# Two causal attention layers with normalisation and top-two expert layers

A Trainium2 kernel in raw Bass, and a series of changes to it. Each change is traced through the code, then its result is given.

The kernel takes eight sequences of 512 tokens through normalisation, attention with one head, experts, attention with sixteen heads, and experts again, keeping the token state in `g.x_tok`. Each phase is a block in which the engines run their own instruction streams, mostly looping over sequences with the first and last bodies written out. Most matrix products use a high and a low part of each operand and three matmul passes; the scalar engine makes the high part and the vector engine the low part. In `experts` a sequence is 24 chunks, and `hidden`, `gate_bank`, `up_bank` and `act_gate` alternate between two buffers while `hidden_parts` cycles through three. Inside a phase, order between engines, and between most dependent instructions of one engine, comes from semaphores, most of which count up over the sequences of the phase.

## The inputs

The reference program's inputs, by name, type and shape:

~~~text
L0_attn_a_x: float32 [8, 512, 128]
L0_attn_a_w_q: float32 [128, 64]
L0_attn_a_w_k: float32 [128, 64]
L0_attn_a_w_v1: float32 [128, 64]
L0_attn_a_w_v2: float32 [64, 128]
L0_attn_b_Q: float32 [64, 128, 16]
L0_attn_b_K: float32 [64, 128, 16]
L0_attn_b_V: float32 [64, 128, 16]
L0_attn_b_W: float32 [128, 64, 16]
L0_ffn_Wg: float32 [8, 128]
L0_ffn_W1: float32 [8, 352, 128]
L0_ffn_W2: float32 [8, 352, 128]
L0_ffn_W3: float32 [8, 128, 352]
~~~

## The kernel

This version passes the check below. Parts that the changes do not touch are left out, as marked.

~~~python
import concourse.bass as bass
from concourse import mybir
from contextlib import ExitStack
F32 = mybir.dt.float32
F32R = mybir.dt.float32r
BF16 = mybir.dt.bfloat16
ALU = mybir.AluOpType
ACT = mybir.ActivationFunctionType
AX = mybir.AxisListType
P = 128
NB, T, D = 8, 512, 128
QT = T // P
KD = 64
NH = 16
NP = NH // 2
NE, EH = 8, 352
NC = 3
EC = NE * NC
LAST = EH - 2 * P
EHP = 2848
EPS = 1e-5
MASKED = -3.0e38
P_AT = [0, 128, 384, 768]
PT_AT = {0: 0, 1: 512, 3: 896, 2: 1024}
PT_BANKS = [((0,), 0, 512), ((1, 3), 512, 512), ((2,), 1024, 256)]
NPT = 1280
def live(b):
    return not isinstance(b, int) or 0 <= b < NB
def wait(eng, sem, value):
    if not isinstance(value, int) or value > 0:
        eng.wait_ge(sem, value)
def wait_apart(nc, dve, g, sem, value):
    wait(dve, sem, value)
    if not isinstance(value, int):
        nc.vector.memset(g.unused[:], 0.0)
def tokens(b):
    return bass.ds(b * T, T)
def tile(b, t):
    return b * QT + t
def three_passes(nc, out, st, mv, start, stop):
    nc.tensor.matmul(out, st[0], mv[0], start=start, stop=False)
    nc.tensor.matmul(out, st[0], mv[1], start=False, stop=False)
    return nc.tensor.matmul(out, st[1], mv[0], start=False, stop=stop)
class Shared:
    pass
def each_sequence(eng, body):
    body(0)
    with eng.Fori(1, NB) as b:
        body(b)
    body(NB)
class Norm:
    def __init__(self, nc, ctx, name, xn=None):
        sb = lambda n, s, d: ctx.enter_context(nc.sbuf_tensor(f"{name}_{n}", s, d))
        sem = lambda n: ctx.enter_context(nc.semaphore(f"{name}_{n}"))
        self.stats = sb("stats", [P, QT, 6], F32)
        self.mv = sb("mv", [P, QT, 2], F32)
        self.veps = sb("veps", [P, QT], F32)
        self.rstd = sb("rstd", [P, QT], F32)
        self.xn = sb("xn", [P, T], F32) if xn is None else xn
        self.stats_done = sem("stats_done")
        self.mv_done = sem("mv_done")
        self.veps_done = sem("veps_done")
        self.rstd_done = sem("rstd_done")
        self.xn_done = sem("xn_done")
        self.xnt_full = sem("xnt_full")
        self.hi_done = sem("hi_done")
        self.lo_done = sem("lo_done")
def norm_stats(nc, dve, g, n, b):
    for t in range(QT):
        nc.vector.bn_stats(n.stats[:, t, :], g.x_tok[:, tile(b, t), :]).then_inc(n.stats_done, 1)
    wait(dve, n.rstd_done, b)
    wait_apart(nc, dve, g, n.stats_done, b * QT + QT)
    for t in range(QT):
        nc.vector.bn_aggr(n.mv[:, t, :], n.stats[:, t, :]).then_inc(n.mv_done, 1)
def norm_rstd(nc, pool, g, n, b):
    wait(pool, n.xn_done, b * QT)
    pool.wait_ge(n.mv_done, b * QT + QT)
    nc.gpsimd.tensor_tensor(n.veps[:], n.mv[:, :, 1], g.eps[:], ALU.add).then_inc(n.veps_done, 1)
    pool.wait_ge(n.veps_done, b + 1)
    nc.gpsimd.tensor_tensor(n.rstd[:], n.veps[:], g.minus_half[:], ALU.pow).then_inc(n.rstd_done, 1)
def norm_apply(nc, dve, g, n, b):
    dve.wait_ge(n.rstd_done, b + 1)
    dve.wait_ge(n.mv_done, b * QT + QT)
    wait(dve, n.xnt_full, b)
    for t in range(QT):
        nc.vector.tensor_scalar(n.xn[:, t * D:t * D + D], g.x_tok[:, tile(b, t), :], n.mv[:, t, 0:1], n.rstd[:, t:t + 1],
# ... lines 87 to 92 left out
def norm_hi(nc, act, g, n, b, bank):
    act.wait_ge(n.xnt_full, b + 1)
    nc.scalar.activation(g.xn_hi[:, tokens(b)], bank[:], ACT.Copy).then_inc(n.hi_done, 1)
def norm_lo(nc, dve, g, n, b, bank):
    dve.wait_ge(n.hi_done, b + 1)
    nc.vector.tensor_tensor(g.xn_lo[:, tokens(b)], bank[:], g.xn_hi[:, tokens(b)].bitcast(F32),
                            ALU.subtract).then_inc(n.lo_done, 1)
def prepare(nc, g, ins):
    x, w_q, w_k, w_v1, w_v2, Q, K, V, W, Wg, W1, W2, W3 = ins
    with ExitStack() as ctx:
        sb = lambda n, s, d: ctx.enter_context(nc.sbuf_tensor(n, s, d))
        pb = lambda n: ctx.enter_context(nc.psum_tensor(n, [P, 512], F32))
        sem = lambda n: ctx.enter_context(nc.semaphore(n))
# ... lines 106 to 114 left out
        bank = [pb(f"prep_bank{i}") for i in range(4)]
        x_in = [sem(f"x_in{b}") for b in range(NB)]
        a_in = sem("a_in")
        wg_in = sem("wg_in")
        f_in = [sem(f"f_in{i}") for i in range(3)]
        b_in = [sem(f"b_in{i}") for i in range(4)]
        zeroed = sem("zeroed")
        consts = sem("consts")
        direct_hi = sem("direct_hi")
        direct_lo = sem("direct_lo")
# ... lines 125 to 154 left out
        def _(sp):
            for b in range(NB):
                sp.dma_start(g.x_tok[:, b * QT:b * QT + QT, :],
                             x[b].rearrange("(t p) d -> p t d", p=P)).then_inc(x_in[b], 16)
                if b == 0:
                    for k in range(2):
                        sp.dma_start(a_raw[:, 0, k * KD:k * KD + KD], w_q).then_inc(a_in, 16)
                        sp.dma_start(a_raw[:, 1, k * KD:k * KD + KD], w_k).then_inc(a_in, 16)
                    sp.dma_start(a_raw[:, 2, 0:KD], w_v1).then_inc(a_in, 16)
                    sp.dma_start(v2_raw[:], w_v2).then_inc(a_in, 16)
            sp.dma_start(wg_raw[:], Wg).then_inc(wg_in, 16)
            for i, w in enumerate((W1, W2)):
                flat = w.rearrange("e h d -> (e h) d").rearrange("(j p) d -> p j d", p=P)
                sp.dma_start(f_raw[i][:, 0:NE * EH].rearrange("p (j d) -> p j d", d=D), flat).then_inc(f_in[i], 16)
            for i, w in enumerate((Q, K, V)):
                sp.dma_start(qkv_raw[i][:], w.rearrange("q d h -> d q h")).then_inc(b_in[i], 16)
            sp.dma_start(qkv_raw[3][:], W).then_inc(b_in[3], 16)
            sp.wait_ge(turned, 7)
            sp.dma_start(w3_raw[:, 0:NE * EH].rearrange("p (e h) -> p e h", e=NE),
                         W3.rearrange("e d h -> d e h")).then_inc(f_in[2], 16)
        @block.gpsimd
        def _(pool):
            nc.gpsimd.memset(g.ident[:], 0.0).then_inc(zeroed, 1)
            nc.gpsimd.memset(g.ident_bf[:], 0.0).then_inc(zeroed, 1)
            nc.gpsimd.memset(g.mask[:], 0.0).then_inc(zeroed, 1)
            nc.gpsimd.memset(g.earlier[:], 0.0).then_inc(zeroed, 1)
            nc.gpsimd.memset(g.minus_half[:], -0.5).then_inc(consts, 1)
            nc.gpsimd.memset(g.eps[:], EPS).then_inc(consts, 1)
            for part in g.wg:
                nc.gpsimd.memset(part[:].bitcast(F32), 0.0).then_inc(consts, 1)
            nc.gpsimd.memset(w3_raw[:, NE * EH:EHP], 0.0).then_inc(consts, 1)
            for part in g.w1 + g.w2:
                nc.gpsimd.memset(part[:, NE * EH:EHP].bitcast(F32), 0.0).then_inc(consts, 1)
            pool.wait_ge(zeroed, 4)
            for idn in (g.ident, g.ident_bf):
                nc.gpsimd.affine_select(out=idn[:], in_=idn[:], compare_op=ALU.not_equal, fill=1.0, base=0,
                                        pattern=[[-1, P]], channel_multiplier=1).then_inc(consts, 1)
            nc.gpsimd.affine_select(out=g.mask[:], in_=g.mask[:], compare_op=ALU.is_ge, fill=MASKED, base=0,
                                    pattern=[[-1, P]], channel_multiplier=1).then_inc(consts, 1)
            nc.gpsimd.affine_select(out=g.earlier[:], in_=g.earlier[:], compare_op=ALU.is_ge, fill=1.0, base=0,
                                    pattern=[[-1, NE], [1, NE]], channel_multiplier=0).then_inc(consts, 1)
            pool.wait_ge(consts, 13)
            with pool.Fori(0, NB) as b:
                norm_rstd(nc, pool, g, n, b)
        @block.vector
        def _(dve):
            dve.wait_ge(consts, 13)
            for i in range(4):
                raw, scale, hi, lo, loaded, count = direct[i]
                dve.wait_ge(direct_hi, i + 1)
                nc.vector.scalar_tensor_tensor(lo, raw, scale, hi.bitcast(F32), ALU.mult,
                                               ALU.subtract).then_inc(direct_lo, 1)
            for b in range(NB):
                dve.wait_ge(x_in[b], 16)
            norm_stats(nc, dve, g, n, 0)
            norm_apply(nc, dve, g, n, 0)
            with dve.Fori(1, NB) as b:
                norm_stats(nc, dve, g, n, b)
                norm_lo(nc, dve, g, n, b - 1, norm_bank[0])
                norm_apply(nc, dve, g, n, b)
            norm_lo(nc, dve, g, n, NB - 1, norm_bank[0])
            dve.wait_ge(b_in[3], 16)
            nc.vector.tensor_scalar(w_perm[:].rearrange("p (h v) -> p h v", h=NH), qkv_raw[3][:].rearrange("p v h -> p h v"), 1.0 / NH, None,
                                    ALU.mult).then_inc(perm_done, 1)
            for i in range(4, len(direct)):
                raw, scale, hi, lo, loaded, count = direct[i]
                dve.wait_ge(direct_hi, i + 1)
                nc.vector.scalar_tensor_tensor(lo, raw, scale, hi.bitcast(F32), ALU.mult,
                                               ALU.subtract).then_inc(direct_lo, 1)
            for i, (tiles, loaded, count, hi, lo) in enumerate(groups):
                dve.wait_ge(turned_hi, i + 1)
                nc.vector.tensor_tensor(lo, bank[i % 4][:, 0:len(tiles) * tiles[0][2]], hi.bitcast(F32),
                                        ALU.subtract).then_inc(turned_lo, 1)
        @block.scalar
        def _(act):
            act.wait_ge(consts, 13)
            for i in range(4):
                raw, scale, hi, lo, loaded, count = direct[i]
                act.wait_ge(loaded, count)
                nc.scalar.activation(hi, raw, ACT.Copy, scale=scale).then_inc(direct_hi, 1)
            with act.Fori(0, NB) as b:
                norm_hi(nc, act, g, n, b, norm_bank[0])
            for i in range(4, len(direct)):
                raw, scale, hi, lo, loaded, count = direct[i]
                act.wait_ge(loaded, count)
                nc.scalar.activation(hi, raw, ACT.Copy, scale=scale).then_inc(direct_hi, 1)
            for i, (tiles, loaded, count, hi, lo) in enumerate(groups):
                act.wait_ge(turned, i + 1)
                nc.scalar.activation(hi, bank[i % 4][:, 0:len(tiles) * tiles[0][2]], ACT.Copy).then_inc(turned_hi, 1)
        @block.tensor
        def _(pe):
            pe.wait_ge(consts, 13)
            norm_transpose(nc, pe, g, n, 0, norm_bank[0])
            with pe.Fori(1, NB) as b:
                pe.wait_ge(n.lo_done, b)
                norm_transpose(nc, pe, g, n, b, norm_bank[0])
            for i, (tiles, loaded, count, hi, lo) in enumerate(groups):
                pe.wait_ge(loaded, count)
                wait(pe, turned_lo, i - 3)
                for k, (src, ident, width) in enumerate(tiles):
                    last = nc.tensor.transpose(bank[i % 4][:, k * width:k * width + width], src, ident)
                last.then_inc(turned, 1)
class Head:
    def __init__(self, nc, ctx, name, g, probs, v_cols):
        sb = lambda n, s, d: ctx.enter_context(nc.sbuf_tensor(f"{name}_{n}", s, d))
        pb = lambda n: ctx.enter_context(nc.psum_tensor(f"{name}_{n}", [P, 512], F32))
        sem = lambda n: ctx.enter_context(nc.semaphore(f"{name}_{n}"))
        self.ident, self.ident_bf, self.mask = g.ident, g.ident_bf, g.mask
        self.probs = [sb(f"probs{i}", [P, NPT], F32) for i in range(probs)]
        self.pt = (sb("pt_hi", [P, NPT], F32R), sb("pt_lo", [P, NPT], F32R))
        self.neg_max = sb("neg_max", [P, QT], F32)
        self.sums = sb("sums", [P, QT], F32)
        self.recip = sb("recip", [P, QT], F32)
        self.v = sb("v", [P, v_cols], F32R)
        self.y = sb("y", [P, T], F32)
        self.y_parts = (sb("y_hi", [P, T], F32R), sb("y_lo", [P, T], F32R))
# ... lines 271 to 301 left out
def head_transpose(nc, pe, hd, u, probs, r, n):
    pe.wait_ge(hd.probs_done, u * QT + QT)
    for k, (key_tiles, at, width) in enumerate(PT_BANKS):
        wait(pe, hd.ring_lo, r + k - 2)
        for j in key_tiles:
            for i in range(j, QT):
# ... lines 308 to 326 left out
def head_exp(nc, act, hd, u, probs):
    wait(act, hd.recip_done, u)
    for i in range(QT):
        act.wait_ge(hd.max_done, u * QT + i + 1)
# ... lines 331 to 333 left out
def head_recip(nc, dve, hd, u):
    dve.wait_ge(hd.exp_done, u * QT + QT)
    wait(dve, hd.probs_done, u * QT)
    nc.vector.reciprocal(hd.recip[:], hd.sums[:]).then_inc(hd.recip_done, 1)
def head_probs(nc, pool, hd, u, probs):
    pool.wait_ge(hd.recip_done, u + 1)
    for i in range(QT):
        part = probs[:, P_AT[i]:P_AT[i] + (i + 1) * P]
        nc.gpsimd.tensor_tensor(part, part, hd.recip[:, i:i + 1].to_broadcast([P, (i + 1) * P]),
                                ALU.mult).then_inc(hd.probs_done, 1)
def head_pv(nc, pe, hd, u, r_end, v_at):
    pe.wait_ge(hd.ring_lo, r_end)
    wait(pe, hd.y_done, u)
    for j in range(QT):
        v = hd.v[:, v_at(j):v_at(j) + 2 * KD]
# ... lines 349 to 352 left out
def head_low(nc, act, hd, u, row, split):
    act.wait_ge(hd.pv_full, u + 1)
    wait(act, hd.y_lo_done, split)
    nc.scalar.activation(hd.y[row:row + KD, :], hd.pv_bank[KD:P, :], ACT.Copy).then_inc(hd.low_done, 1)
def head_y(nc, dve, hd, u, row):
# ... lines 358 to 377 left out
def attention_a(nc, g):
    RA = 6
    with ExitStack() as ctx:
        hd = Head(nc, ctx, "a", g, 1, QT * 2 * KD)
        sb = lambda n, s, d: ctx.enter_context(nc.sbuf_tensor(n, s, d))
# ... lines 383 to 387 left out
        block = ctx.enter_context(nc.Block())
        def steps(eng, body):
            for b in range(4):
                body(b)
# ... lines 392 to 398 left out
        def _(sp):
            load_x_cur(sp, g, hd, 0)
            with sp.Fori(1, NB) as b:
                sp.wait_ge(hd.filled, t_at(b - 1) + 4)
                load_x_cur(sp, g, hd, b)
        @block.gpsimd
        def _(pool):
            def body(b):
                if live(b):
                    head_probs(nc, pool, hd, b, hd.probs[0])
                if live(b - 3):
                    norm_rstd(nc, pool, g, n, b - 3)
            steps(pool, body)
        @block.tensor
        def _(pe):
            def body(b):
                if live(b - 4):
                    norm_transpose(nc, pe, g, n, b - 4, hd.aux_bank)
                if live(b - 3):
                    pe.wait_ge(hd.y_lo_done, b - 2)
                    wait(pe, hd.z_done, b - 3)
                    three_passes(nc, hd.z_bank[:], [w[:] for w in g.a_wv2], [y[0:KD, :] for y in hd.y_parts],
                                 True, True).then_inc(hd.z_full, 1)
                if live(b - 2):
                    head_pv(nc, pe, hd, b - 2, t_at(b - 2) + 4, lambda j: j * 2 * KD)
                if live(b - 1):
                    r = t_at(b - 1)
                    head_transpose(nc, pe, hd, b - 1, hd.probs[0], r, 2)
                    pe.wait_ge(hd.ring_lo, r + 1)
                    pe.wait_ge(hd.x_cur_in, b * 32)
                    for t in range(QT):
                        last = three_passes(nc, hd.ring[2][:, t * KD:t * KD + KD],
                                            [x[:, t * P:t * P + P] for x in hd.x_cur],
                                            [g.a_wv1[0][:], g.a_wv1[1][:]], True, True)
                    last.then_inc(hd.filled, 1)
                if live(b):
                    for k, w in enumerate((g.a_wq, g.a_wk)):
                        wait(pe, hd.ring_lo, b * RA + k - 2)
                        three_passes(nc, hd.ring[k][:], [w[0][:], w[1][:]],
                                     [x[:, tokens(b)] for x in (g.xn_hi, g.xn_lo)], True,
                                     True).then_inc(hd.filled, 1)
                if live(b - 3):
                    wait(pe, n.lo_done, b - 3)
                    output_transpose(nc, pe, hd, b - 3)
                if live(b):
                    pe.wait_ge(hd.ring_lo, b * RA + 2)
                    for i in range(QT):
                        wait(pe, hd.exp_done, b * QT + i - 1)
                        keys = (i + 1) * P
                        for part in range(2):
                            nc.tensor.matmul(hd.s_bank[i % 2][:, 0:keys], q_stack[:, i * P:i * P + P],
                                             k_twice[part][:, 0:keys], start=(part == 0), stop=False)
                        head_mask(nc, hd, i).then_inc(hd.s_full, 1)
            steps(pe, body)
        @block.scalar
        def _(act):
            def body(b):
                if live(b - 4):
                    norm_hi(nc, act, g, n, b - 4, hd.aux_bank)
                if live(b - 2):
                    head_low(nc, act, hd, b - 2, 0, b - 2)
                if live(b - 1):
                    head_transposed_hi(nc, act, hd, t_at(b - 1), 2)
                    split_hi(nc, act, hd, t_at(b - 1) + 3, 2, v_parts[0], v_bank)
                if live(b):
                    split_hi(nc, act, hd, b * RA, 0, q_stack[:])
                    split_hi(nc, act, hd, b * RA + 1, 1, k_twice[0][:])
                if live(b - 3):
                    output_copy(nc, act, hd, b - 3)
                if live(b - 2):
                    act.wait_ge(hd.y_done, b - 1)
                    nc.scalar.activation(hd.y_parts[0][0:KD, :], hd.y[0:KD, :], ACT.Copy).then_inc(hd.y_hi_done, 1)
                if live(b):
                    head_exp(nc, act, hd, b, hd.probs[0])
            steps(act, body)
        @block.vector
        def _(dve):
            def body(b):
                if live(b - 4):
                    norm_lo(nc, dve, g, n, b - 4, hd.aux_bank)
                if live(b - 2):
                    head_y(nc, dve, hd, b - 2, 0)
                if live(b - 1):
                    head_transposed_lo(nc, dve, hd, t_at(b - 1), 2)
                    split_lo(nc, dve, hd, t_at(b - 1) + 3, 2, v_parts[1], v_parts[0], v_bank)
                if live(b):
                    dve.wait_ge(hd.ring_hi, b * RA + 1)
                    nc.vector.tensor_tensor(q_stack[KD:P, :], hd.ring[0][KD:P, :], q_stack[KD:P, :].bitcast(F32),
                                            ALU.subtract).then_inc(hd.ring_lo, 1)
                    split_lo(nc, dve, hd, b * RA + 1, 1, k_twice[1][:], k_twice[0][:])
                if live(b - 2):
                    dve.wait_ge(hd.y_hi_done, b - 1)
                    nc.vector.tensor_tensor(hd.y_parts[1][0:KD, :], hd.y[0:KD, :], hd.y_parts[0][0:KD, :].bitcast(F32),
                                            ALU.subtract).then_inc(hd.y_lo_done, 1)
                if live(b):
                    head_max(nc, dve, hd, b)
                    head_recip(nc, dve, hd, b)
                if live(b - 3):
                    output_add(nc, dve, g, hd, b - 3)
                    norm_stats(nc, dve, g, n, b - 3)
                    norm_apply(nc, dve, g, n, b - 3)
            steps(dve, body)
def experts(nc, g, name, out=None):
    with ExitStack() as ctx:
        sb = lambda n, s, d: ctx.enter_context(nc.sbuf_tensor(f"{name}_{n}", s, d))
        pb = lambda n: ctx.enter_context(nc.psum_tensor(f"{name}_{n}", [P, 512], F32))
        sem = lambda n: ctx.enter_context(nc.semaphore(f"{name}_{n}"))
# ... lines 506 to 510 left out
        scores_t = sb("scores_t", [P, T], F32)
        scores = sb("scores", [P, QT * NE], F32)
        better = sb("better", [P, QT * NE, NE], F32)
        equal = sb("equal", [P, QT * NE, NE], F32)
# ... lines 515 to 518 left out
        y_bank = [pb(f"y_bank{i}") for i in range(2)]
        turn_bank = pb("turn_bank")
        gate_full = sem("gate_full")
        up_full = sem("up_full")
        silu_done = sem("silu_done")
        hidden_done = sem("hidden_done")
        hi_done = sem("hi_done")
        lo_done = sem("lo_done")
        chunk_done = sem("chunk_done")
        y_copied = sem("y_copied")
# ... lines 529 to 532 left out
        sc_turned = sem("sc_turned")
        sc_read = sem("sc_read")
        compared = sem("compared")
        weight_done = sem("weight_done")
        stored = sem("stored")
        block = ctx.enter_context(nc.Block())
        def lagging(b, c, lag):
            return (b, c - lag) if c >= lag else (b - 1, c - lag + EC)
        @block.tensor
        def _(pe):
            def turn(b, e):
                pe.wait_ge(y_copied, b * NE + e + 1)
                wait(pe, added, b * NE + e)
                if e == 0:
                    pe.wait_ge(sc_read, b + 1)
                if e == 1 and out is None:
                    wait(pe, n.lo_done, b)
                for t in range(QT):
                    last = nc.tensor.transpose(turn_bank[:, t * P:t * P + P], y_sb[:, t * P:t * P + P], g.ident[:])
                last.then_inc(y_turned, 1)
            def body(b):
                for c in range(EC):
                    m = b * EC + c
                    e, k = divmod(c, NC)
                    if live(b):
                        mv = [x[:, tokens(b)] for x in (g.xn_hi, g.xn_lo)]
                        cols = slice(e * EH + k * P, e * EH + k * P + P)
                        wait(pe, silu_done, m - 1)
                        three_passes(nc, gate_bank[c % 2][:], [w[:, cols] for w in g.w1], mv, True,
                                     True).then_inc(gate_full, 1)
                        wait(pe, hidden_done, m - 1)
                        three_passes(nc, up_bank[c % 2][:], [w[:, cols] for w in g.w2], mv, True,
                                     True).then_inc(up_full, 1)
                        if c == 4:
                            wait(pe, added, b * NE)
                            three_passes(nc, turn_bank[:], [w[:] for w in g.wg], mv, True,
                                         True).then_inc(sc_full, 1)
                        if c == 5:
                            pe.wait_ge(sc_copied, b + 1)
                            for t in range(QT):
                                last = nc.tensor.transpose(turn_bank[:, t * P:t * P + P],
                                                           scores_t[:, t * P:t * P + P], g.ident[:])
                            last.then_inc(sc_turned, 1)
                    if out is None and c == 8 and live(b - 1):
                        pe.wait_ge(added, b * NE + (1 if live(b) else 0))
                        norm_transpose(nc, pe, g, n, b - 1, turn_bank)
                    b6, c6 = lagging(b, c, 6)
                    if c6 % NC == 0 and live(b6):
                        turn(b6, c6 // NC)
                    b2, c2 = lagging(b, c, 2)
                    if live(b2):
                        e2, k2 = divmod(c2, NC)
                        pe.wait_ge(lo_done, m - 1)
                        if k2 == 0:
                            wait(pe, y_copied, b2 * NE + e2 - 1)
                        rows = LAST if k2 == NC - 1 else P
                        st = [w[0:rows, c2 * P:c2 * P + P] for w in g.w3]
                        mv2 = [h[0:rows, :] for h in hidden_parts[c2 % 3]]
                        three_passes(nc, y_bank[e2 % 2][:], st, mv2, k2 == 0, k2 == NC - 1).then_inc(chunk_done, 1)
            each_sequence(pe, body)
        @block.scalar
        def _(act):
            def body(b):
                for c in range(EC):
                    m = b * EC + c
                    if live(b):
                        act.wait_ge(gate_full, m + 1)
                        wait(act, hidden_done, m - 1)
                        nc.scalar.activation(act_gate[c % 2][:], gate_bank[c % 2][:], ACT.Silu).then_inc(silu_done, 1)
                        if c == 4:
                            act.wait_ge(sc_full, b + 1)
                            nc.scalar.activation(scores_t[:], turn_bank[:], ACT.Copy).then_inc(sc_copied, 1)
                    b1, c1 = lagging(b, c, 1)
                    if live(b1):
                        act.wait_ge(hidden_done, m)
                        wait(act, chunk_done, m - 3)
                        nc.scalar.activation(hidden_parts[c1 % 3][0][:], hidden[c1 % 2][:],
                                             ACT.Copy).then_inc(hi_done, 1)
                    b5, c5 = lagging(b, c, 5)
                    if c5 % NC == 0 and live(b5):
                        e5 = c5 // NC
                        act.wait_ge(chunk_done, b5 * EC + c5 + NC)
                        wait(act, y_turned, b5 * NE + e5)
                        nc.scalar.activation(y_sb[:], y_bank[e5 % 2][:], ACT.Copy).then_inc(y_copied, 1)
                    if out is None and c == 8 and live(b - 1):
                        norm_hi(nc, act, g, n, b - 1, turn_bank)
            each_sequence(act, body)
        @block.vector
        def _(dve):
            def add(b, e):
                dve.wait_ge(y_turned, b * NE + e + 1)
                if e == 0:
                    dve.wait_ge(weight_done, b + 1)
                wait(dve, added, b * NE + e)
                for t in range(QT):
                    rows = g.x_tok[:, tile(b, t), :]
                    last = nc.vector.scalar_tensor_tensor(rows, turn_bank[:, t * P:t * P + P],
                                                          weight[:, t * NE + e:t * NE + e + 1], rows,
                                                          ALU.mult, ALU.add)
                last.then_inc(added, 1)
            def rank_experts(b):
                dve.wait_ge(sc_turned, b + 1)
                nc.vector.tensor_copy(scores[:].rearrange("p (t e) -> p t e", t=QT),
                                      turn_bank[:].rearrange("p (t e) -> p t e", t=QT)[:, :, 0:NE]).then_inc(sc_read, 1)
                dve.wait_ge(sc_read, b + 1)
                other = scores[:].rearrange("p (t j) -> p t j", t=QT).unsqueeze(2).to_broadcast([P, QT, NE, NE])
                this = scores[:].rearrange("p (t e) -> p t e", t=QT).unsqueeze(3).to_broadcast([P, QT, NE, NE])
                by4 = lambda a: a[:].rearrange("p (t e) j -> p t e j", t=QT)
                nc.vector.tensor_tensor(by4(better), other, this, ALU.is_gt).then_inc(compared, 1)
                nc.vector.tensor_tensor(by4(equal), other, this, ALU.is_equal).then_inc(compared, 1)
                dve.wait_ge(compared, b * 5 + 2)
                nc.vector.tensor_tensor(by4(equal), by4(equal),
                                        g.earlier[:].unsqueeze(1).to_broadcast([P, QT, NE, NE]),
                                        ALU.mult).then_inc(compared, 1)
                dve.wait_ge(compared, b * 5 + 3)
                nc.vector.tensor_tensor(better[:], better[:], equal[:], ALU.add).then_inc(compared, 1)
                dve.wait_ge(compared, b * 5 + 4)
                nc.vector.tensor_reduce(rank[:], better[:], AX.X, ALU.add).then_inc(compared, 1)
                dve.wait_ge(compared, b * 5 + 5)
                nc.vector.scalar_tensor_tensor(weight[:], rank[:], 2.0, scores[:], ALU.is_lt,
                                               ALU.mult).then_inc(weight_done, 1)
            def body(b):
                for c in range(EC):
                    m = b * EC + c
                    if live(b):
                        dve.wait_ge(up_full, m + 1)
                        dve.wait_ge(silu_done, m + 1)
                        wait(dve, lo_done, m - 1)
                        nc.vector.tensor_tensor(hidden[c % 2][:], act_gate[c % 2][:], up_bank[c % 2][:],
                                                ALU.mult).then_inc(hidden_done, 1)
                    b1, c1 = lagging(b, c, 1)
                    if live(b1):
                        dve.wait_ge(hi_done, m)
                        hi, lo = hidden_parts[c1 % 3]
                        nc.vector.tensor_tensor(lo[:], hidden[c1 % 2][:], hi[:].bitcast(F32),
                                                ALU.subtract).then_inc(lo_done, 1)
                    if c == 5 and live(b):
                        rank_experts(b)
                    b6, c6 = lagging(b, c, 6)
                    if c6 % NC == 0 and live(b6):
                        add(b6, c6 // NC)
                    if out is None and live(b - 1):
                        if c == 4:
                            wait_apart(nc, dve, g, added, b * NE)
                            norm_stats(nc, dve, g, n, b - 1)
                        if c == 7:
                            norm_apply(nc, dve, g, n, b - 1)
                        if c == 8:
                            norm_lo(nc, dve, g, n, b - 1, turn_bank)
            each_sequence(dve, body)
        @block.gpsimd
        def _(pool):
            if out is None:
                with pool.Fori(0, NB) as b:
                    norm_rstd(nc, pool, g, n, b)
        @block.sync
        def _(sp):
            if out is not None:
                with sp.Fori(0, NB) as b:
                    sp.wait_ge(added, b * NE + NE)
                    sp.dma_start(out[bass.ds(b * T, T), :].rearrange("(t p) d -> p t d", p=P),
                                 g.x_tok[:, bass.ds(b * QT, QT), :]).then_inc(stored, 16)
                sp.wait_ge(stored, NB * 16)
def attention_b(nc, g):
    VQ = 4
    VW = QT * VQ * 2 * KD
    turn_at, qk_at, v_at, at = [], {}, {}, 0
    for h in range(NH):
        if h % 2 and h < NH - 1:
            qk_at[(h + 1) // 2] = at
            at += 2
        turn_at.append(at)
        at += 3
        if h == 0:
            qk_at[0] = at
            at += 2
        if h % VQ == 0:
            v_at[h // VQ] = at
            at += 2
    RB = at
    assert RB % 3 == 0
    with ExitStack() as ctx:
        hd = Head(nc, ctx, "b", g, 2, 2 * VW)
        sb = lambda n, s, d: ctx.enter_context(nc.sbuf_tensor(n, s, d))
# ... lines 717 to 729 left out
        def _(sp):
            load_x_cur(sp, g, hd, 0)
            with sp.Fori(1, NB) as b:
                sp.wait_ge(hd.filled, entry(b - 1, qk_at[NP - 1] + 2))
                load_x_cur(sp, g, hd, b)
        @block.gpsimd
        def _(pool):
            def body(b):
                for h in range(NH):
                    if live(b):
                        head_probs(nc, pool, hd, b * NH + h, hd.probs[h % 2])
                    if live(b - 1) and h == 3:
                        norm_rstd(nc, pool, g, n, b - 1)
            each_sequence(pool, body)
        @block.tensor
        def _(pe):
            def project(b, p):
                for i, w in enumerate((g.b_q, g.b_k)):
                    r = entry(b, qk_at[p] + i)
                    wait(pe, hd.ring_lo, r - 2)
                    three_passes(nc, hd.ring[(qk_at[p] + i) % 3][:], [v[:, p * P:p * P + P] for v in w],
                                 [x[:] for x in hd.x_cur], True, True).then_inc(hd.filled, 1)
            def values(b, quarter):
                cols = slice(quarter * VQ * KD, (quarter + 1) * VQ * KD)
                for i in range(2):
                    r = entry(b, v_at[quarter] + i)
                    wait(pe, hd.ring_lo, r - 2)
                    for j in range(2):
                        t = 2 * i + j
# ... lines 759 to 761 left out
                    last.then_inc(hd.filled, 1)
            def scores(b, h):
                if h % 2 == 0:
                    pe.wait_ge(hd.ring_lo, entry(b, qk_at[h // 2] + 2))
                rows = slice(h % 2 * KD, h % 2 * KD + KD)
                for i in range(QT):
                    wait(pe, hd.exp_done, (b * NH + h) * QT + i - 1)
                    keys = (i + 1) * P
                    st = [v[rows, i * P:i * P + P] for v in q]
                    mv = [v[rows, 0:keys] for v in k]
                    three_passes(nc, hd.s_bank[i % 2][:, 0:keys], st, mv, True, False)
                    head_mask(nc, hd, i).then_inc(hd.s_full, 1)
            def body(b):
                for h in range(NH):
                    u = b * NH + h
                    b2, h2 = head_at(b, h, 2)
                    b1, h1 = head_at(b, h, 1)
                    if live(b) and h:
                        scores(b, h)
                    if live(b) and h % 2 and h < NH - 1:
                        project(b, (h + 1) // 2)
                    if live(b2):
                        v0 = h2 // VQ % 2 * VW + h2 % VQ * 2 * KD
                        r_end = entry(b, turn_at[h - 1] + 3) if h else entry(b - 1, turn_at[NH - 1] + 3)
                        head_pv(nc, pe, hd, u - 2, r_end, lambda j: v0 + j * VQ * 2 * KD)
                    if live(b1):
                        head_transpose(nc, pe, hd, u - 1, hd.probs[h1 % 2], entry(b, turn_at[h]), turn_at[h])
                    if live(b) and h == 0:
                        pe.wait_ge(hd.x_cur_in, b * 32 + 32)
                        project(b, 0)
                    if live(b) and h % VQ == 0:
                        values(b, h // VQ)
                    b4, h4 = head_at(b, h, 4)
                    if h4 % 2 == 0 and live(b4):
                        p = h4 // 2
                        pe.wait_ge(hd.y_lo_done, b4 * NP + p + 1)
                        if p == 0:
                            wait(pe, hd.z_done, b4)
                        last = three_passes(nc, hd.z_bank[:], [w[:, p * P:p * P + P] for w in g.b_w],
                                            [y[:] for y in hd.y_parts], p == 0, p == NP - 1)
                        if p == NP - 1:
                            last.then_inc(hd.z_full, 1)
                    if live(b) and h == 0:
                        scores(b, 0)
                    if live(b - 1) and h == 3:
                        output_transpose(nc, pe, hd, b - 1)
                    if live(b - 1) and h == 6:
                        norm_transpose(nc, pe, g, n, b - 1, hd.aux_bank)
            each_sequence(pe, body)
        @block.scalar
        def _(act):
            def project_hi(b, p):
                for i, v in enumerate((q, k)):
                    split_hi(nc, act, hd, entry(b, qk_at[p] + i), qk_at[p] + i, v[0][:])
            def body(b):
                for h in range(NH):
                    u = b * NH + h
                    b3, h3 = head_at(b, h, 3)
                    if live(b) and h:
                        head_exp(nc, act, hd, u, hd.probs[h % 2])
                    if live(b) and h % 2 and h < NH - 1:
                        project_hi(b, (h + 1) // 2)
                    b2, h2 = head_at(b, h, 2)
                    if live(b2):
                        head_low(nc, act, hd, u - 2, h2 % 2 * KD, b2 * NP + h2 // 2)
                    if live(head_at(b, h, 1)[0]):
                        head_transposed_hi(nc, act, hd, entry(b, turn_at[h]), turn_at[h])
                    if live(b) and h == 0:
                        project_hi(b, 0)
                    if live(b) and h % VQ == 0:
                        for i in range(2):
                            hi, lo, bank = v_parts(h // VQ, i)
                            split_hi(nc, act, hd, entry(b, v_at[h // VQ] + i), v_at[h // VQ] + i, hi, bank)
                    if h3 % 2 == 0 and live(b3):
                        act.wait_ge(hd.y_done, u - 1)
                        nc.scalar.activation(hd.y_parts[0][:], hd.y[:], ACT.Copy).then_inc(hd.y_hi_done, 1)
                    if live(b) and h == 0:
                        head_exp(nc, act, hd, u, hd.probs[0])
                    if live(b - 1) and h == 2:
                        output_copy(nc, act, hd, b - 1)
                    if live(b - 1) and h == 6:
                        norm_hi(nc, act, g, n, b - 1, hd.aux_bank)
            each_sequence(act, body)
        @block.vector
        def _(dve):
            def project_lo(b, p):
                for i, v in enumerate((q, k)):
                    split_lo(nc, dve, hd, entry(b, qk_at[p] + i), qk_at[p] + i, v[1][:], v[0][:])
            def body(b):
                for h in range(NH):
                    u = b * NH + h
                    b3, h3 = head_at(b, h, 3)
                    b2, h2 = head_at(b, h, 2)
                    if live(b) and h:
                        head_max(nc, dve, hd, u)
                    if live(b) and h % 2 and h < NH - 1:
                        project_lo(b, (h + 1) // 2)
                    if live(b2):
                        head_y(nc, dve, hd, u - 2, h2 % 2 * KD)
                    if live(b) and h:
                        head_recip(nc, dve, hd, u)
                    if live(head_at(b, h, 1)[0]):
                        head_transposed_lo(nc, dve, hd, entry(b, turn_at[h]), turn_at[h])
                    if live(b) and h == 0:
                        project_lo(b, 0)
                    if live(b) and h % VQ == 0:
                        for i in range(2):
                            hi, lo, bank = v_parts(h // VQ, i)
                            split_lo(nc, dve, hd, entry(b, v_at[h // VQ] + i), v_at[h // VQ] + i, lo, hi, bank)
                    if h3 % 2 == 0 and live(b3):
                        dve.wait_ge(hd.y_hi_done, b3 * NP + h3 // 2 + 1)
                        nc.vector.tensor_tensor(hd.y_parts[1][:], hd.y[:], hd.y_parts[0][:].bitcast(F32),
                                                ALU.subtract).then_inc(hd.y_lo_done, 1)
                    if live(b) and h == 0:
                        head_max(nc, dve, hd, u)
                        head_recip(nc, dve, hd, u)
                    if live(b - 1) and h == 3:
                        output_add(nc, dve, g, hd, b - 1)
                        norm_stats(nc, dve, g, n, b - 1)
                    if live(b - 1) and h == 5:
                        norm_apply(nc, dve, g, n, b - 1)
                    if live(b - 1) and h == 6:
                        norm_lo(nc, dve, g, n, b - 1, hd.aux_bank)
            each_sequence(dve, body)
def build(nc, ins, out):
    g = Shared()
    with ExitStack() as ctx:
        sb = lambda n, s, d: ctx.enter_context(nc.sbuf_tensor(n, s, d))
# ... lines 890 to 904 left out
        with ExitStack() as first:
            sb1 = lambda n, s: first.enter_context(nc.sbuf_tensor(n, s, F32R))
# ... lines 907 to 914 left out
_INS = ['L0_attn_a_x', 'L0_attn_a_w_q', 'L0_attn_a_w_k', 'L0_attn_a_w_v1', 'L0_attn_a_w_v2', 'L0_attn_b_Q',
        'L0_attn_b_K', 'L0_attn_b_V', 'L0_attn_b_W', 'L0_ffn_Wg', 'L0_ffn_W1', 'L0_ffn_W2', 'L0_ffn_W3']
def kernel(**inputs):
# ... lines 918 to 923 left out
    for name in _INS:
        a = _np.ascontiguousarray(inputs[name])
        arrays[f"in_{name}_dram"] = a
        args.append(nc.dram_tensor(f"in_{name}_dram", a.shape, _mybir.dt.from_np(a.dtype), kind="ExternalInput").ap())
    out = nc.dram_tensor("out_0_dram", (NB * T, D), _mybir.dt.float32, kind="ExternalOutput").ap()
# ... lines 929 to 932 left out
~~~

## The check

Each version is built for the chip and then run in the instruction-level simulator with its race detector on. The run must end, and the outputs must be finite and agree with the reference within bounds. A version can fail by a data race (a PSUM bank conflict among them), a semaphore race, a deadlock, NaN or inf, wrong values, a read of memory that it has not written, or a refusal by the build. The simulator fills memory that was never written with NaN and refuses most reads of bytes that still belong to an earlier tile.

## Change 1, to the kernel above

~~~diff
--- before.py
+++ after.py
@@ -657,7 +657,7 @@
                     if live(b):
                         dve.wait_ge(up_full, m + 1)
                         dve.wait_ge(silu_done, m + 1)
-                        wait(dve, lo_done, m - 1)
+                        wait(dve, hi_done, m - 1)
                         nc.vector.tensor_tensor(hidden[c % 2][:], act_gate[c % 2][:], up_bank[c % 2][:],
                                                 ALU.mult).then_inc(hidden_done, 1)
                     b1, c1 = lagging(b, c, 1)
~~~

Before the vector engine writes `hidden[c % 2]`, the change makes it wait for `hi_done` at `m - 1` instead of `lo_done` at `m - 1`. Two things are to be checked: whether the subtract that reads `hidden[c % 2]` two chunks earlier is finished before the new write, and whether `hi_done` at `m - 1` covers the scalar engine's last read of that buffer.

With `EC` at 24, `hidden[c % 2]` is rewritten every second chunk. The vector engine multiplies chunk 0 into `hidden[0]`, multiplies chunk 1, then issues chunk 0's subtract, which reads `hidden[0]` and raises `lo_done` to 1. At chunk 2 it overwrites `hidden[0]` after `wait(dve, hi_done, m - 1)`, a count of 1. The subtract had itself waited for that count through `dve.wait_ge(hi_done, m)` with `m` at 1, so the wait says nothing about the subtract's end. `up_full` and `silu_done` at 3 reach back only to `hidden_done` at 1, chunk 0's multiply; the tensor engine's wait for `lo_done` at 1 stands behind chunk 2's `up_full` matmuls. The write is unordered against the subtract's read.

The scalar engine's copy of chunk 0 raises `hi_done` to 1, so its read is covered.

The Trainium skill's VectorE page measures stale data for a read after a write; for this write after a read, the check's race detector decides.

Verdict: it fails with a data race.

Result: the version failed with a data race.

~~~text
RaceCondition: Single-core race (core 0)
WRITE(f1_hidden0) without proper synchronization with prior op READ(f1_hidden0) which is DVE instruction #367, but this WRITE is only synchronized with DVE instructions through #365.
Prior Instruction I-2857 : DVE TensorTensor wait:S[f1_hi_done]>=1 out=[dt.float32r@f1_hidden_lo0_set:[[512, 128], [1, 512]]] in=[dt.float32@f1_hidden0_set:[[512, 128], [1, 512]], dt.float32@f1_hidden_hi0_set:[[512, 128], [1, 512]]] op=AluOpType.subtract  update:S[f1_lo_done]++1
Current Instruction I-2861 : DVE TensorTensor wait:S[f1_hi_done]>=1 out=[dt.float32@f1_hidden0_set:[[512, 128], [1, 512]]] in=[dt.float32@f1_act_gate0_set:[[512, 128], [1, 512]], dt.float32@f1_up_bank0_set:[[512, 128], [1, 512]]] op=AluOpType.mult  update:S[f1_hidden_done]++1
~~~

## Change 2, to the kernel above

~~~diff
--- before.py
+++ after.py
@@ -193,12 +193,12 @@
                                     pattern=[[-1, P]], channel_multiplier=1).then_inc(consts, 1)
             nc.gpsimd.affine_select(out=g.earlier[:], in_=g.earlier[:], compare_op=ALU.is_ge, fill=1.0, base=0,
                                     pattern=[[-1, NE], [1, NE]], channel_multiplier=0).then_inc(consts, 1)
-            pool.wait_ge(consts, 13)
+            pool.wait_ge(consts, 12)
             with pool.Fori(0, NB) as b:
                 norm_rstd(nc, pool, g, n, b)
         @block.vector
         def _(dve):
-            dve.wait_ge(consts, 13)
+            dve.wait_ge(consts, 12)
             for i in range(4):
                 raw, scale, hi, lo, loaded, count = direct[i]
                 dve.wait_ge(direct_hi, i + 1)
@@ -227,7 +227,7 @@
                                         ALU.subtract).then_inc(turned_lo, 1)
         @block.scalar
         def _(act):
-            act.wait_ge(consts, 13)
+            act.wait_ge(consts, 12)
             for i in range(4):
                 raw, scale, hi, lo, loaded, count = direct[i]
                 act.wait_ge(loaded, count)
~~~

The change lowers the `consts` threshold from 13 to 12 for GpSimd, the vector engine and the scalar engine in `prepare`, and leaves the tensor engine at 13. Two things are to be checked: whether a count of 12 covers every constant and padding write that these three engines depend on, and whether `g.earlier` is complete before `rank_experts` reads it.

GpSimd raises `consts` for `g.minus_half`, `g.eps`, two `g.wg` parts, the `w3_raw` padding, four paddings of `g.w1` and `g.w2`, two identities, `g.mask` and lastly `g.earlier`: 1 + 1 + 2 + 1 + 4 + 2 + 1 + 1 = 13. By the Trainium skill's GPSIMD Engine Reference, a core starts an instruction after its share of the one before, and an instruction completes when all eight cores are done. Completions therefore come in program order, and at 12 only the `g.earlier` select can be open. `norm_rstd` reads increments 1 and 2; the `g.wg` clears and paddings are 3 to 9.

`rank_experts` reads `g.earlier` on the vector engine, in a later block. Within `prepare` that engine passes `dve.wait_ge(turned_hi, i + 1)`. The scalar engine raises `turned_hi` after `act.wait_ge(turned, i + 1)`, and the tensor engine raises `turned` behind `pe.wait_ge(consts, 13)`. The chain carries the thirteenth completion to the reader.

Verdict: it passes the check.

Result: the version passed the check.

## Change 3, to the kernel above

~~~diff
--- before.py
+++ after.py
@@ -45,7 +45,8 @@
     pass
 def each_sequence(eng, body):
     body(0)
-    with eng.Fori(1, NB) as b:
+    body(1)
+    with eng.Fori(2, NB) as b:
         body(b)
     body(NB)
 class Norm:
@@ -194,7 +195,8 @@
             nc.gpsimd.affine_select(out=g.earlier[:], in_=g.earlier[:], compare_op=ALU.is_ge, fill=1.0, base=0,
                                     pattern=[[-1, NE], [1, NE]], channel_multiplier=0).then_inc(consts, 1)
             pool.wait_ge(consts, 13)
-            with pool.Fori(0, NB) as b:
+            norm_rstd(nc, pool, g, n, 0)
+            with pool.Fori(1, NB) as b:
                 norm_rstd(nc, pool, g, n, b)
         @block.vector
         def _(dve):
@@ -227,7 +229,7 @@
                                         ALU.subtract).then_inc(turned_lo, 1)
         @block.scalar
         def _(act):
-            act.wait_ge(consts, 13)
+            act.wait_ge(consts, 12)
             for i in range(4):
                 raw, scale, hi, lo, loaded, count = direct[i]
                 act.wait_ge(loaded, count)
@@ -243,7 +245,7 @@
                 nc.scalar.activation(hi, bank[i % 4][:, 0:len(tiles) * tiles[0][2]], ACT.Copy).then_inc(turned_hi, 1)
         @block.tensor
         def _(pe):
-            pe.wait_ge(consts, 13)
+            pe.wait_ge(consts, 12)
             norm_transpose(nc, pe, g, n, 0, norm_bank[0])
             with pe.Fori(1, NB) as b:
                 pe.wait_ge(n.lo_done, b)
@@ -683,7 +685,8 @@
         @block.gpsimd
         def _(pool):
             if out is None:
-                with pool.Fori(0, NB) as b:
+                norm_rstd(nc, pool, g, n, 0)
+                with pool.Fori(1, NB) as b:
                     norm_rstd(nc, pool, g, n, b)
         @block.sync
         def _(sp):
~~~

The change peels sequence 1 out of `each_sequence` and sequence 0 out of two `norm_rstd` loops, and lowers the scalar and tensor engines' `consts` waits to 12. Two things are to be checked: whether the peeled bodies keep every wait and separation their accesses need when `b` is an integer, and whether 12 increments cover all that both engines use from GpSimd's setup.

`each_sequence` now runs `body(0)`, `body(1)`, six trips from 2 to 7, and `body(NB)`, so every sequence is served once. `live` is true for the integers 0 and 1 and for a loop index, so `body(1)` takes the branches a trip would. Its thresholds are the same numbers: `wait(dve, lo_done, m - 1)` asks for 23 + `c`. In `wait_apart` an integer drops only the memset of `g.unused`; the wait stays, so sequence 0's `bn_aggr` still follows `stats_done` at 4. In the peeled `norm_rstd`, `b * QT` is 0, a count that needs no increment, and one call plus seven trips makes eight.

GpSimd raises `consts` 13 times. By the Trainium skill's GPSIMD Engine Reference each core takes instructions in order and completion needs all eight, so 12 leaves only the last open, the `g.earlier` select. The identities are increments 10 and 11, `g.mask` 12, the paddings earlier. `rank_experts` reads `g.earlier` on the vector engine, which keeps `dve.wait_ge(consts, 13)`.

Verdict: it passes the check.

Result: the version passed the check.

## Change 4, on top of change 3

This one passes the check and is taken as given; a later change starts from it.

~~~diff
--- before.py
+++ after.py
@@ -229,7 +229,7 @@
                                         ALU.subtract).then_inc(turned_lo, 1)
         @block.scalar
         def _(act):
-            act.wait_ge(consts, 12)
+            act.wait_ge(consts, 13)
             for i in range(4):
                 raw, scale, hi, lo, loaded, count = direct[i]
                 act.wait_ge(loaded, count)
@@ -245,7 +245,7 @@
                 nc.scalar.activation(hi, bank[i % 4][:, 0:len(tiles) * tiles[0][2]], ACT.Copy).then_inc(turned_hi, 1)
         @block.tensor
         def _(pe):
-            pe.wait_ge(consts, 12)
+            pe.wait_ge(consts, 13)
             norm_transpose(nc, pe, g, n, 0, norm_bank[0])
             with pe.Fori(1, NB) as b:
                 pe.wait_ge(n.lo_done, b)
~~~

## Change 5, to the kernel above

~~~diff
--- before.py
+++ after.py
@@ -194,7 +194,8 @@
             nc.gpsimd.affine_select(out=g.earlier[:], in_=g.earlier[:], compare_op=ALU.is_ge, fill=1.0, base=0,
                                     pattern=[[-1, NE], [1, NE]], channel_multiplier=0).then_inc(consts, 1)
             pool.wait_ge(consts, 13)
-            with pool.Fori(0, NB) as b:
+            norm_rstd(nc, pool, g, n, 0)
+            with pool.Fori(1, NB) as b:
                 norm_rstd(nc, pool, g, n, b)
         @block.vector
         def _(dve):
@@ -657,7 +658,7 @@
                     if live(b):
                         dve.wait_ge(up_full, m + 1)
                         dve.wait_ge(silu_done, m + 1)
-                        wait(dve, lo_done, m - 1)
+                        wait(dve, hi_done, m - 1)
                         nc.vector.tensor_tensor(hidden[c % 2][:], act_gate[c % 2][:], up_bank[c % 2][:],
                                                 ALU.mult).then_inc(hidden_done, 1)
                     b1, c1 = lagging(b, c, 1)
~~~

The change peels sequence 0 out of the `norm_rstd` loop in `prepare`, and makes the vector engine's write of `hidden[c % 2]` wait on `hi_done` instead of `lo_done`. Two things are to be checked: whether both earlier readers of `hidden[c % 2]` are finished before it is overwritten, and whether `n.veps` and `n.rstd` are free when the peeled `norm_rstd` writes them.

`hidden[c % 2]` has two readers per chunk: the scalar engine's copy, which raises `hi_done`, and the vector engine's subtract, which raises `lo_done`. At chunk 2 the vector engine overwrites `hidden[0]` once `hi_done` is 1. Chunk 0's copy raised that count, so the copy has finished. Chunk 0's subtract was issued on the vector engine after chunk 1's multiply, and its own wait was `dve.wait_ge(hi_done, m)` with `m` at 1, the same count. Its end shows only in `lo_done`. The other waits, `up_full` and `silu_done` at 3, lead back to `hidden_done` at 1, which is chunk 0's multiply. Queue order fixes when the subtract is issued, not when its read ends, so the overwrite races with that read.

The peeled `norm_rstd` skips `wait(pool, n.xn_done, b * QT)` because the value is 0, and a loop trip at 0 would ask for the same zero. It still waits for `mv_done` at 4 and `veps_done` at 1, and `norm_apply` reads `n.rstd` only after `rstd_done` at 1. That place holds.

Verdict: it fails with a data race.

Result: the version failed with a data race.

~~~text
RaceCondition: Single-core race (core 0)
WRITE(f1_hidden0) without proper synchronization with prior op READ(f1_hidden0) which is DVE instruction #367, but this WRITE is only synchronized with DVE instructions through #365.
Prior Instruction I-2861 : DVE TensorTensor wait:S[f1_hi_done]>=1 out=[dt.float32r@f1_hidden_lo0_set:[[512, 128], [1, 512]]] in=[dt.float32@f1_hidden0_set:[[512, 128], [1, 512]], dt.float32@f1_hidden_hi0_set:[[512, 128], [1, 512]]] op=AluOpType.subtract  update:S[f1_lo_done]++1
Current Instruction I-2865 : DVE TensorTensor wait:S[f1_hi_done]>=1 out=[dt.float32@f1_hidden0_set:[[512, 128], [1, 512]]] in=[dt.float32@f1_act_gate0_set:[[512, 128], [1, 512]], dt.float32@f1_up_bank0_set:[[512, 128], [1, 512]]] op=AluOpType.mult  update:S[f1_hidden_done]++1
~~~

## Change 6, to the kernel above

~~~diff
--- before.py
+++ after.py
@@ -683,7 +683,8 @@
         @block.gpsimd
         def _(pool):
             if out is None:
-                with pool.Fori(0, NB) as b:
+                norm_rstd(nc, pool, g, n, 0)
+                with pool.Fori(1, NB) as b:
                     norm_rstd(nc, pool, g, n, b)
         @block.sync
         def _(sp):
~~~

The change takes sequence 0 of GpSimd's `norm_rstd` loop in `experts` out as a straight-line call and starts the loop at 1. Two things are to be checked: whether `n.veps` and `n.rstd` need no wait on `n.xn_done` at sequence 0, and whether `n.veps_done` and `n.rstd_done` reach the counts awaited in every later sequence.

`norm_rstd` starts with `wait(pool, n.xn_done, b * QT)`. For the integer 0 the helper emits nothing; in a loop trip at 0 the threshold would be 0, which needs no increment, so neither form delays the engine. The reader of `n.rstd` is `norm_apply`, whose call for sequence 0 stands behind `dve.wait_ge(n.rstd_done, b + 1)`, a count of 1 that this very call raises. `n.veps` is read by GpSimd's own `ALU.pow` after `veps_done` at 1. Nothing in this phase reads either buffer before sequence 0 writes it.

The straight call and seven trips from 1 to 7 make eight calls, each adding 1 to `veps_done` and to `rstd_done`. The trip at `b` waits for `veps_done` at `b + 1`, and `norm_apply` for `rstd_done` at `b + 1`, up to 8. `norm_stats` asks for `rstd_done` at `b`, at most 7. The call sits under `if out is None:`, the condition that also guards the printed `norm_stats` and `norm_apply` calls in `experts`.

Verdict: it passes the check.

Result: the version passed the check.

## Change 7, on top of change 4

~~~diff
--- before.py
+++ after.py
@@ -634,8 +634,7 @@
                 last.then_inc(added, 1)
             def rank_experts(b):
                 dve.wait_ge(sc_turned, b + 1)
-                nc.vector.tensor_copy(scores[:].rearrange("p (t e) -> p t e", t=QT),
-                                      turn_bank[:].rearrange("p (t e) -> p t e", t=QT)[:, :, 0:NE]).then_inc(sc_read, 1)
+                nc.vector.tensor_copy(scores[:], turn_bank[:, 0:QT * NE]).then_inc(sc_read, 1)
                 dve.wait_ge(sc_read, b + 1)
                 other = scores[:].rearrange("p (t j) -> p t j", t=QT).unsqueeze(2).to_broadcast([P, QT, NE, NE])
                 this = scores[:].rearrange("p (t e) -> p t e", t=QT).unsqueeze(3).to_broadcast([P, QT, NE, NE])
@@ -659,7 +658,7 @@
                     if live(b):
                         dve.wait_ge(up_full, m + 1)
                         dve.wait_ge(silu_done, m + 1)
-                        wait(dve, lo_done, m - 1)
+                        wait(dve, hi_done, m - 1)
                         nc.vector.tensor_tensor(hidden[c % 2][:], act_gate[c % 2][:], up_bank[c % 2][:],
                                                 ALU.mult).then_inc(hidden_done, 1)
                     b1, c1 = lagging(b, c, 1)
~~~

The change fills `scores` from the first `QT * NE` columns of `turn_bank` instead of `NE` columns per token tile, and replaces `lo_done` by `hi_done` before the `hidden` write. Two things are to be checked: whether both earlier readers of `hidden[c % 2]` are finished before the overwrite, and whether the copied columns hold all four tiles' expert scores in the order `rank_experts` uses.

In sequence 0 the vector engine multiplies chunk 0 into `hidden[0]`, multiplies chunk 1, and issues chunk 0's subtract, which reads `hidden[0]` after `hi_done` reaches 1. At chunk 2 it overwrites `hidden[0]`, again after `hi_done` at 1. That count proves the scalar engine's copy of chunk 0 is finished. It was already met when the subtract was allowed to start, so it proves nothing about the subtract's read, which ends at `lo_done` 1. `up_full` and `silu_done` at 3 rest on `hidden_done` at 1, chunk 0's multiply. The overwrite and the read are unordered.

The tensor engine transposes tile `t` into `turn_bank[:, t * P:t * P + P]`, so its eight scores lie at columns 128 × `t` to 128 × `t` + 7. The new copy takes columns 0 to 31, all in tile 0's block; tiles 1 to 3 receive columns that are not their scores. This second fault gives wrong routing, but `rank_experts` runs at `c` 5 and outputs are compared after the run, while the race arises at chunk 2.

Verdict: it fails with a data race.

Result: the version failed with a data race.

~~~text
RaceCondition: Single-core race (core 0)
WRITE(f1_hidden0) without proper synchronization with prior op READ(f1_hidden0) which is DVE instruction #367, but this WRITE is only synchronized with DVE instructions through #365.
Prior Instruction I-3394 : DVE TensorTensor wait:S[f1_hi_done]>=1 out=[dt.float32r@f1_hidden_lo0_set:[[512, 128], [1, 512]]] in=[dt.float32@f1_hidden0_set:[[512, 128], [1, 512]], dt.float32@f1_hidden_hi0_set:[[512, 128], [1, 512]]] op=AluOpType.subtract  update:S[f1_lo_done]++1
Current Instruction I-3398 : DVE TensorTensor wait:S[f1_hi_done]>=1 out=[dt.float32@f1_hidden0_set:[[512, 128], [1, 512]]] in=[dt.float32@f1_act_gate0_set:[[512, 128], [1, 512]], dt.float32@f1_up_bank0_set:[[512, 128], [1, 512]]] op=AluOpType.mult  update:S[f1_hidden_done]++1
~~~
